# A change to a kernel

A Trainium2 kernel in raw Bass. Each change is traced through the code before it is run; then its result is given, and at the end why.

## The kernel

This version passes the check below. Parts that the changes do not touch are left out, as marked.

~~~python
from contextlib import ExitStack
import concourse.bass as bass
from concourse import mybir
P = 128
F32 = mybir.dt.float32
BF16 = mybir.dt.bfloat16
I32 = mybir.dt.int32
U32 = mybir.dt.uint32
ALU = mybir.AluOpType
ACT = mybir.ActivationFunctionType
AX = mybir.AxisListType.X
MAX = bass.bass_isa.ReduceOp.max
HEADS, HID = 4, 64
FEAT = HEADS * HID
ROW = FEAT + HEADS
WIDE = FEAT + 2 * HEADS
# ... lines 17 to 23 stand in the diff
NOWHERE = -1.0e6
class Chain:
    def __init__(self, eng, sem, start=0):
        self.eng, self.sem, self.start, self.n = eng, sem, start, 0
# ... lines 28 to 31 left out
def pace(eng, n, steps, ring=2):
# ... lines 33 to 36 left out
    def turn(i, c, known):
# ... lines 38 to 49 left out
class Mem:
    taken = []
    def __init__(self, nc, ctx, stage=""):
        self.nc, self.ctx, self.stage = nc, ctx, stage
    def sb(self, name, shape, dt=F32):
        return self.ctx.enter_context(self.nc.sbuf_tensor(self.stage + name, shape, dt))
    def ps(self, name, shape=(P, 512), dt=F32):
        return self.ctx.enter_context(self.nc.psum_tensor(self.stage + name, list(shape), dt))
    def sem(self, name):
        handle = self.nc.alloc_semaphore(name=name)
        Mem.taken.append(handle)
        return handle
# ... lines 62 to 68 left out
        self.N, self.E = n, e
# ... lines 70 to 72 left out
        self.NG = -(-e // GE)
# ... lines 74 to 84 left out
def wait(eng, sem, count):
    if not isinstance(count, int) or count > 0:
        eng.wait_ge(sem, count)
# ... lines 88 to 96 left out
def one(n):
    return bass.ds(n, 1)
def at1(t, n):
    return t[:, bass.ds(n, 1), :].squeeze(1)
def build_constants(nc, M, K, S):
# ... lines 102 to 105 left out
    count = M.sb("count", [P, P])
    part_i = M.sb("part_i", [P, 1], I32)
    part = M.sb("part", [P, 1])
    eps = M.sb("eps", [P, 1])
    real = M.sb("real", [P, 1])
    K.update(ident=ident, ones=ones, zeros=zeros, count=count, part=part, eps=eps, real=real)
# ... lines 112 to 114 left out
        def _(pool):
            pool.memset(ident[:, :], 0.0).then_inc(filled, 1)
            pool.wait_ge(filled, 1)
            pool.affine_select(out=ident[:, :], in_=ident[:, :], compare_op=ALU.not_equal, fill=1.0, base=0,
                               pattern=[[-1, P]], channel_multiplier=1)
            pool.iota(count_i[:, :], pattern=[[1, P]], base=0, channel_multiplier=0)
            pool.iota(part_i[:, :], pattern=[[1, 1]], base=0, channel_multiplier=1).then_inc(counted, 1)
        @block.vector
        def _(dve):
            dve.memset(ones[:, :], 1.0)
            dve.memset(zeros[:, :], 0.0)
            dve.memset(eps[:, :], EPS)
            dve.wait_ge(counted, 1)
            dve.tensor_copy(count[:, :], count_i[:, :])
            dve.tensor_copy(part[:, :], part_i[:, :]).then_inc(counted, 1)
            dve.wait_ge(counted, 2)
            dve.tensor_scalar(real[:, :], part[:, :], float(S.TAIL), None, ALU.is_lt)
def build_edge_tables(nc, M, K, S, src, dst, mod_rows):
    N, E, NG, NT, GT, LAST = S.N, S.E, S.NG, S.NT, S.GT, S.LAST
# ... lines 134 to 139 left out
    spread_ok = M.sb("spread_ok", [1, 1], I32)
    lw = M.sb("lead_w", [GT, NT])
    K.update(src_t=src_t, mod_t=mod_t, win_t=win_t, first_w=first_w, in_first=in_first, in_next=in_next,
             spread_ok=spread_ok, lead_w=lw)
    loaded_d, loaded_s, filled = M.sem("edge_dst_loaded"), M.sem("edge_src_loaded"), M.sem("edge_filled")
    step, rows_ready, padded = M.sem("edge_step"), M.sem("edge_rows_ready"), M.sem("edge_padded")
# ... lines 146 to 148 left out
        T = Mem(nc, scope)
# ... lines 150 to 170 left out
        turn = [T.ps(f"turn{i}") for i in range(2)]
# ... lines 172 to 196 left out
            def _(pool):
                pool.memset(raw_s[:, NT - 1, :], 0).then_inc(filled, 1)
                pool.wait_ge(spread_in, 1)
                pool.partition_all_reduce(widest[:, :], wide[:, :], GT, MAX).then_inc(spread_max, 1)
# ... lines 201 to 239 left out
                    dve.tensor_scalar(in_first[:, g], hi, K["part"][:, 0:1], None, ALU.is_le)
                    dve.tensor_scalar(in_next[:, g], hi, K["part"][:, 0:1], None, ALU.is_gt).then_inc(taken, 1)
# ... lines 242 to 272 left out
def build_any_degrees(nc, M, K, S):
    NG, NW = S.NG, S.NW
    ok = K["spread_ok"]
    built, used, done, step = M.sem("deg_built"), M.sem("deg_used"), M.sem("deg_done"), M.sem("deg_step")
    Q = 4 * CH
    with ExitStack() as scope:
        T = Mem(nc, scope)
# ... lines 280 to 293 left out
                    dve.tensor_copy(cb[:, :], K["count"][:, :])
# ... lines 295 to 328 left out
def build_gcn_input(nc, M, K, S, x, W_gcn, mod_rows):
    N, NW, NWP, TAIL, WB, NB, NG = S.N, S.NW, S.NWP, S.TAIL, S.WB, S.NB, S.NG
    EIGHT = 8
# ... lines 332 to 334 left out
    cleared, w_in, step = M.sem("gi_cleared"), M.sem("gi_weights"), M.sem("gi_step")
# ... lines 336 to 342 left out
        T = Mem(nc, scope)
# ... lines 344 to 348 left out
        stage = T.sb("gi_stage", [P, 2, FEAT])
        xt = T.sb("gi_xt", [P, 2, FEAT])
        mods = T.sb("gi_mods", [P, RING, EIGHT, GE], BF16)
        equal = T.sb("gi_equal", [P, MINE, GE], BF16)
        away = T.sb("gi_away", [P, EIGHT - MINE, GE], BF16)
        same = T.sb("gi_same", [P, EIGHT - MINE, GE], BF16)
        less_p = T.sb("gi_less_p", [P, 1])
        ps_t = [T.ps(f"gi_pt{i}") for i in range(2)]
        ps_o = [T.ps(f"gi_po{i}") for i in range(2)]
# ... lines 358 to 379 left out
                dve.tensor_scalar(less_p[:, :], K["part"][:, :], -1.0, None, ALU.mult)
# ... lines 381 to 409 left out
                        dve.tensor_scalar(equal[:, q, :], mods[:, c % RING, q, :], K["part"][:, 0:1], 0.0,
                                          ALU.is_equal, ALU.add,
                                          accum_out=K["tally"][:, one(EIGHT * o + q)]).then_inc(counted, 1)
# ... lines 413 to 446 left out
            def _(pe):
                pe.wait_ge(w_in, 16)
                linear(pe, K, S, 2, stage, ps_t, xt, ps_o, wg, HID, staged, turned, copied, product, placed)
def build_fast_degrees(nc, M, K, S):
    NG, NW, NT, GT = S.NG, S.NW, S.NT, S.GT
# ... lines 452 to 454 left out
    with ExitStack() as scope:
        T = Mem(nc, scope, "fd_")
        share = T.sb("share", [P, 2, NG])
        at = T.sb("at", [GT, NT, 2, NW])
        next_w = T.sb("next_w", [GT, NT])
        rows = T.sb("rows", [GT, NT, 2, P])
# ... lines 461 to 499 left out
def build_gcn_table(nc, M, K, S, table):
    NW, WB, NB = S.NW, S.WB, S.NB
# ... lines 502 to 504 left out
    with nc.Block() as block:
        @block.vector
        def _(dve):
            link = Chain(dve, step)
            link(dve.tensor_scalar(K["deg"][:, :], K["deg"][:, :], 1.0, 1.0, ALU.add, ALU.max))
            dve.wait_ge(rooted, 1)
            link(dve.reciprocal(dinv[:, :], K["deg"][:, :]))
            for b in range(NB):
                v = feat[:, b * WB:(b + 1) * WB, 0:HID]
                dve.tensor_tensor(v, v, dinv[:, b * WB:(b + 1) * WB].unsqueeze(2).to_broadcast([P, WB, HID]),
                                  ALU.mult).then_inc(placed, 1)
        @block.scalar
        def _(act):
            act.wait_ge(step, 1)
            act.activation(K["deg"][:, :], K["deg"][:, :], ACT.Sqrt).then_inc(rooted, 1)
        @block.sync
        def _(sp):
            for b in range(NB):
                sp.wait_ge(placed, b + 1)
                rows = table[b * WB * P:(b + 1) * WB * P, :].rearrange("(w p) f -> p w f", p=P)
                sp.dma_start(rows, feat[:, b * WB:(b + 1) * WB, 0:HID]).then_inc(stored, 16)
            sp.wait_ge(stored, 16 * NB)
def linear(pe, K, S, parts, stage, ps_t, xt, ps_o, weights, width, staged, turned, copied, product, placed):
    def turn(i, c):
# ... lines 529 to 534 left out
    def multiply(i, c):
# ... lines 536 to 538 left out
        for k in range(parts):
            mm = pe.matmul(ps_o[slot][:, 0:width], xt[:, slot, k * P:k * P + P], weights[:, k, 0:width],
                           start=(k == 0), stop=(k == parts - 1))
        mm.then_inc(product, 1)
    pace(pe, S.NW, [(turn, 1), (multiply, 0)])
# ... lines 544 to 549 stand in the diff
                 logit=T.sb("logit", [P, 2, CH, HEADS]), msg=T.sb("msg", [P, 2, CH, ROW]),
                 ps_near=[T.ps(f"ps_near{i}") for i in range(2)])
# ... lines 552 to 558 stand in the diff
    rows_in = [M.sem(f"{L}rows_in{j}") for j in range(RING)]
    hot_built, summed, added = M.sem(L + "hot_built"), M.sem(L + "summed"), M.sem(L + "added")
    if gat:
        mod_in = [M.sem(f"{L}mod_in{j}") for j in range(RING)]
# ... lines 563 to 590 stand in the diff
            wait(act, near_made, g - 3)
            if j == 0:
                act.load(regs, K["first_w"][0:1, bass.ds(g, RING)])
            w = act.snap(regs[j], min_val=0, max_val=S.NW - 1)
            for side, mask in enumerate(("in_first", "in_next")):
                ins = act.activation(B["tab"][:, j, side, :], K["tab24"][:, bass.ds(w + side, 1), :].squeeze(1),
# ... lines 597 to 611 stand in the diff
            for k in range(CH):
                for side in range(2):
                    mm = pe.matmul(B["ps_near"][b][:, 24 * k:24 * k + 24], B["hot_t"][:, j, k * P:(k + 1) * P],
# ... lines 615 to 637 stand in the diff
            dve.wait_ge(summed, g + 1)
            wait(dve, added, g)
            for side, mask in enumerate(("in_first", "in_next")):
                to = feat[:, bass.ds(w + side, 1), 0:width].squeeze(1)
                ins = dve.scalar_tensor_tensor(out=to, in0=B["ps_sum"][b][:, 0:width],
                                               scalar=K[mask][:, one(g)], in1=to, op0=ALU.mult,
# ... lines 644 to 679 stand in the diff
        G.update(relb=T.sb("relb", [P, CH, P]), hot_t=T.sb("hot_tf", [P, GE]), ps_rel=T.ps("ps_rel"),
                 ps_as=T.ps("ps_as"), asb=T.sb("asb", [P, CH, P]), top=T.sb("top", [P, 1]),
                 masked=T.sb("masked", [P, GE]))
    return G
def any_edges(L, M, K, S, B, G, table, width, gat, maxima=False):
    NG, NW = S.NG, S.NW
    feat = K["feat"]
    names = ("step", "rows_in", "spread", "looked", "weighed", "summed", "window", "begun")
    step, rows_in, spread, looked, weighed, summed, window, begun = [M.sem(L + "any_" + n) for n in names]
# ... lines 689 to 694 left out
    def gather(pool):
        def pair(w, g, n):
            pool.wait_ge(step, STEPS * n + 2)
            pool.sem_inc(begun, 1)
            for k in range(CH):
                pool.indirect_dma_start(B["rows"][:, 0, k, :], None, table,
                                        bass.IndirectOffsetOnAxis(ap=B["idx"][:, 0, k:k + 1], axis=0)
                                        ).then_inc(rows_in, 16)
        pairs(pool, pair)
    def act_program(act):
        def pair(w, g, n):
            act.wait_ge(step, STEPS * n + 9)
            act.activation(B["msg"][:, 0, :, FEAT:ROW], B["logit"][:, 0, :, :], ACT.Exp).then_inc(weighed, 1)
        if gat and not maxima:
            pairs(act, pair)
    def pe_program(pe):
# ... lines 711 to 737 left out
    def dve_program(dve):
        count = K["count"][:, :].unsqueeze(1).to_broadcast([P, CH, P])
        relc = rel[:, :].unsqueeze(2).to_broadcast([P, CH, P])
        def largest(link, w, n):
            link(dve.tensor_scalar(G["hot_t"][:, :], G["ps_rel"][:, :], K["part"][:, 0:1], None, ALU.is_equal))
            link(dve.tensor_scalar(G["hot_t"][:, :], G["hot_t"][:, :], 1.0, 1.0e30, ALU.subtract, ALU.mult))
            dve.wait_ge(rows_in, 64 * n + 64)
# ... lines 745 to 752 left out
        def sums(link, w, n):
            link(dve.tensor_tensor(B["hot"][:, 0, :, :], count, relc, ALU.is_equal))
            if gat:
# ... lines 756 to 761 left out
                dve.wait_ge(rows_in, 64 * n + 64)
                link(dve.tensor_tensor(logit, B["rows"][:, 0, :, FEAT:ROW], near[:, :, 0:HEADS], ALU.add))
# ... lines 764 to 769 left out
                rows = B["rows"][:, 0, :, 0:FEAT].rearrange("p c (h f) -> p c h f", h=HEADS)
# ... lines 771 to 776 left out
        with dve.Fori(0, NW) as w:
            dve.wait_ge(window, w + 1)
            dve.tensor_scalar(win[:, :], win[:, :], 1.0, None, ALU.add).then_inc(window, 1)
            with dve.Fori(0, NG) as g:
# ... lines 781 to 783 left out
                dve.tensor_copy(B["idx"][:, 0, :], at1(K["src_t"], g))
# ... lines 785 to 787 left out
                if gat:
                    link(dve.tensor_copy(G["relb"][:, :, :], relc))
                if maxima:
                    dve.wait_ge(spread, n + 1)
                    largest(link, w, n)
# ... lines 793 to 799 stand in the diff
        G = general_buffers(T, gat)
# ... lines 801 to 807 stand in the diff
            ok = eng.value_load(flag[0:1, 0:1], min_val=0, max_val=1)
            with eng.If(ok != 0):
                one_way(eng)
            if other_way:
                with eng.Else():
                    other_way(eng)
        with nc.Block() as block:
            @block.gpsimd
            def _(pool):
                either(pool, fast["gather"], slow["gather"])
            @block.scalar
            def _(act):
                either(act, fast["act"], slow["act"] if gat else None)
            @block.tensor
            def _(pe):
                either(pe, fast["pe"], slow["pe"])
            @block.vector
            def _(dve):
                dve.tensor_copy(B["count"][:, :], K["count"][:, :]).then_inc(begun, 1)
                dve.wait_ge(begun, 1)
                if gat:
                    dve.tensor_copy(own, K["feat"][:, 0:S.NW, FEAT:ROW]).then_inc(begun, 1)
                    dve.wait_ge(begun, 2)
                    body = K["feat"][:, 0:S.NW, 0:FEAT].rearrange("p w (h f) -> p w h f", h=HEADS)
                    dve.tensor_tensor(body, body, own.unsqueeze(3).to_broadcast([P, S.NW, HEADS, HID]),
# ... lines 833 to 842 stand in the diff
    step, ranged, all_max, selfed = M.sem(L + "att_step"), M.sem(L + "att_ranged"), M.sem(L + "att_max"), M.sem(L + "att_self")
    shift, near = K["shift_src"], K["near_tab"]
    flag = M.sb(L + "flag", [1, 1], I32)
    a_s = feat[:, :, FEAT:ROW]
    a_d = feat[:, :, ROW:WIDE]
    with ExitStack() as scope:
        T = Mem(nc, scope, L + "att_")
        own = T.sb("own_range", [P, 2 * HEADS])
# ... lines 851 to 855 left out
        with nc.Block() as block:
            @block.gpsimd
            def _(pool):
                pool.wait_ge(ranged, 1)
                pool.partition_all_reduce(all_[:, :], own[:, :], P, MAX).then_inc(all_max, 1)
            @block.vector
            def _(dve):
                link = Chain(dve, step)
                by_head = feat[:, 0:NW, FEAT:ROW].rearrange("p w h -> p h w")
                dve.tensor_reduce(own[:, 0:HEADS], by_head, AX, ALU.max)
                link(dve.tensor_reduce(least[:, :], by_head, AX, ALU.min))
                dve.tensor_scalar(own[:, HEADS:2 * HEADS], least[:, :], -1.0, None, ALU.mult).then_inc(ranged, 1)
                dve.wait_ge(all_max, 1)
                dve.tensor_copy(shift[:, :, :], all_[:, 0:HEADS].unsqueeze(1).to_broadcast([P, NWP, HEADS]))
                link(dve.tensor_tensor(span[:, :], all_[:, 0:HEADS], all_[:, HEADS:2 * HEADS], ALU.add))
                dve.tensor_copy(okf[:, 1:2], K["spread_ok"][:, :])
                link(dve.tensor_reduce(widest[:, :], span[:, :], AX, ALU.max))
                link(dve.tensor_scalar(okf[:, 0:1], widest[0:1, :], SAFE, None, ALU.is_le))
                dve.tensor_tensor(flag[:, :], okf[:, 0:1], okf[:, 1:2], ALU.mult)
    with ExitStack() as scope:
        T = Mem(nc, scope, L + "att_")
        B = dict(idx=T.sb("idx", [P, 1, CH], I32), rows=T.sb("rows", [P, 1, CH, ROW]))
        G = general_buffers(T, True)
        own_max = any_edges(L + "max_", M, K, S, B, G, table, ROW, True, maxima=True)
        begun = M.sem(L + "att_begun")
        with nc.Block() as block:
            @block.gpsimd
            def _(pool):
                when(pool, flag, False, own_max["gather"])
            @block.tensor
            def _(pe):
                when(pe, flag, False, own_max["pe"])
            @block.vector
            def _(dve):
                def program(dve):
                    dve.tensor_copy(shift[:, 0:NW, :], feat[:, 0:NW, FEAT:ROW]).then_inc(begun, 1)
                    dve.wait_ge(begun, 1)
                    own_max["dve"](dve)
                when(dve, flag, False, program)
    with ExitStack() as scope:
        T = Mem(nc, scope, L + "att_")
        own_l = T.sb("own_logit", [P, NWP, HEADS])
        own_w = T.sb("own_weight", [P, NWP, HEADS])
        rest = T.sb("tab_rest", [P, NWP, 2 * HEADS])
        part = K["tab24"][:, :, :].rearrange("p w (v s) -> p w v s", s=3)
        with nc.Block() as block:
            @block.scalar
            def _(act):
                act.wait_ge(step, 9)
                act.activation(own_w[:, :, :], own_l[:, :, :], ACT.Exp).then_inc(selfed, 1)
# ... lines 906 to 931 left out
        def _(sp):
            with nc.allow_non_contiguous_dma(reason="a layer's few parameters down the partitions"):
                for n, params in enumerate(layers):
                    for j, x in enumerate(params):
                        kf = min(x.shape[0], P)
                        kp = x.shape[0] // kf
                        sp.dma_start(cols[0:kf, n, j, 0:kp], x.rearrange("(k p) -> p k", p=kf)
                                     ).then_inc(K["cols_in"], 16)
# ... lines 940 to 944 left out
def norm_programs(T, M, K, S, L, layer, F, gat):
    NW, TAIL = S.NW, S.TAIL
    feat = K["feat"]
    KP = 1 if F <= P else 2
    KF = F // KP
    GW = 512 // (KP * P)
    NT = -(-NW // GW)
# ... lines 952 to 957 left out
    both = T.sb("both", [P, KP, 2])
# ... lines 959 to 965 left out
    def dve_program(dve, between=None):
# ... lines 967 to 1009 left out
        dve.sem_inc(ready, 1)
    def act_program(act):
        if layer == 0:
            act.wait_ge(K["cols_in"], K["cols_all"])
        for t in range(NT):
            v = feat[0:KF, windows(t), 0:KP * P]
            n = v.shape[1]
            ps = ps_t[t % 2][0:KF, 0:n * KP * P].rearrange("p (w f) -> p w f", w=n)
            act.wait_ge(turned, t + 1)
            if gat:
                act.copy(v, ps).then_inc(copied, 1)
            else:
                act.activation(v, ps, ACT.Relu, bias=bias).then_inc(copied, 1)
        act.wait_ge(step, 2)
        act.activation(std[0:KF, :], both[0:KF, :, 1], ACT.Sqrt, bias=K["eps"][0:KF, 0:1]).then_inc(rooted, 1)
        act.wait_ge(ready, 1)
    def pe_program(pe, between=None):
        for t in range(NT):
# ... lines 1028 to 1030 left out
            for j, n in enumerate(range(ws.start, ws.stop)):
                for k in range(KP):
                    at = (j * KP + k) * P
# ... lines 1034 to 1038 left out
    return dict(dve=dve_program, act=act_program, pe=pe_program, scale=scale, shift=shift, ps=ps_t, copied=copied,
                turns=NT)
def build_layer_input(nc, L, M, K, S, layer, F, elu, W, a_src, a_dst, table):
    NW = S.NW
    feat = K["feat"]
    KP = 1 if F <= P else 2
    KF = F // KP
    QW = 4
    NQ = -(-NW // QW)
    SLOTS = 3
    WS = S.WB // 2
    NSEND = NW // WS
# ... lines 1051 to 1056 stand in the diff
        scale, shift = norm["scale"], norm["shift"]
        w = T.sb("w", [P, KP, WIDE])
        wt = T.sb("w_turned", [P, 2, F])
        heads = T.sb("heads", [P, 2, 2 * HEADS])
        shf = T.sb("shf", [P, SLOTS, QW, KP * P])
        ex = T.sb("ex", [P, SLOTS, QW, KP * P])
        stage = T.sb("stage", [P, SLOTS, QW, KP * P])
        ps_o = [T.ps(f"po{i}") for i in range(4)]
# ... lines 1065 to 1072 left out
        with nc.Block() as block:
            @block.sync
            def _(sp):
                sp.dma_start(w[0:KF, :, 0:FEAT], W.rearrange("(k p) f -> p k f", p=KF)).then_inc(w_in, 16)
                sp.wait_ge(cleared, 1)
                with nc.allow_non_contiguous_dma(reason="a head's 64 values down the partitions"):
                    for h in range(HEADS):
                        rows = slice(HID * (h % 2), HID * (h % 2) + HID)
                        for q, a in enumerate((a_src, a_dst)):
                            col = q * HEADS + h
                            sp.dma_start(heads[rows, h // 2, col:col + 1],
                                         a[h:h + 1, :].rearrange("a f -> f a")).then_inc(w_in, 16)
                for b in range(NSEND):
                    sp.wait_ge(placed, (b + 1) * WS)
                    rows = table[b * WS * P:(b + 1) * WS * P, :].rearrange("(w p) f -> p w f", p=P)
                    sp.dma_start(rows, feat[:, b * WS:(b + 1) * WS, 0:ROW]).then_inc(stored, 16)
                sp.wait_ge(stored, 16 * NSEND)
# ... lines 1090 to 1095 stand in the diff
                    dve.wait_ge(made, n)
                    dve.tensor_copy(out, src).then_inc(got, 1)
                def weights():
                    for j in range(2):
                        for k in range(KP):
                            n = j * KP + k
                            widen(n + 1, ps_w[:, 0:KF], wt[:, j, k * KF:(k + 1) * KF], wt_made, wt_got)
# ... lines 1103 to 1105 left out
                def line(q):
                    to = shf if elu else stage
                    if elu:
                        wait(dve, staged, q - (SLOTS - 1))
                    elif q >= SLOTS:
                        dve.wait_ge(product, last(q - SLOTS))
# ... lines 1112 to 1118 left out
                def unite(q):
                    dve.wait_ge(shifted, q + 1)
                    dve.wait_ge(clipped, q + 1)
                    if q >= SLOTS:
                        dve.wait_ge(product, last(q - SLOTS))
                    dve.tensor_tensor(some(stage, q), some(ex, q), some(shf, q), ALU.max).then_inc(staged, 1)
                turns(NQ, [(clip, 0), (line, 1), (unite, 0)] if elu else [(line, 0)])
            @block.scalar
            def _(act):
                norm["act"](act)
                def expo(q):
                    wait(act, staged, q - (SLOTS - 1))
                    for k in range(KP):
                        ins = act.activation(some(ex, q, k), feat[:, four(q), k * P:(k + 1) * P], ACT.Exp,
                                             scale=scale[:, k:k + 1], bias=shift[:, k:k + 1])
                    ins.then_inc(exped, 1)
                def place(q):
                    for n in range(four(q).start, four(q).stop):
                        act.wait_ge(product, n + 1)
                        act.activation(feat[:, n, 0:WIDE], ps_o[n % 4][:, 0:WIDE], ACT.Copy).then_inc(placed, 1)
                turns(NQ, ([(expo, 2)] if elu else []) + [(place, 0)])
            @block.tensor
            def _(pe):
                def weights():
# ... lines 1143 to 1149 left out
                    pe.wait_ge(wt_got, 2 * KP)
                    for k in range(KP):
                        wait(pe, wa_got, k)
                        for j in range(2):
                            mm = pe.matmul(ps_a[0:KF, 0:2 * HEADS], wt[:, j, k * KF:(k + 1) * KF], heads[:, j, :],
                                           start=(j == 0), stop=(j == 1))
# ... lines 1156 to 1168 stand in the diff
    table0 = nc.dram_tensor("gcn_table", (S.NW * P, HID), F32).ap()
    build_constants(nc, M, K, S)
    load_columns(nc, M, K, S, [gcn] + [g[3:6] for g in gats] + [ffn[0:2]])
    K["feat"] = M.sb("feat", [P, S.NWP, WIDE])
    with ExitStack() as scope:
        T = Mem(nc, scope)
# ... lines 1175 to 1177 left out
        build_edge_tables(nc, T, K, S, src, dst, mod_rows)
        K["dinv"] = T.sb("dinv", [P, S.NW])
        with ExitStack() as part:
            D = Mem(nc, part)
            K["deg"] = D.sb("deg", [P, S.NW])
            K["tally"] = D.sb("tally", [P, S.NG])
            build_any_degrees(nc, D, K, S)
# ... lines 1185 to 1198 stand in the diff
    feat = K["feat"]
    QW = 4
    NQ = -(-NW // QW)
    BQ = 4
    NB = -(-NQ // BQ)
    HALF = NW // 2
    SLOTS = 3
# ... lines 1206 to 1212 left out
    x_in = [M.sem(f"ffi_x_in{j}") for j in range(SLOTS)]
    with ExitStack() as scope:
        T = Mem(nc, scope, "ffi_")
# ... lines 1216 to 1224 left out
        tiny = T.sb("tiny", [P, 1])
        wr = T.sb("wr", [P, 2, EX])
        brb = T.sb("brb", [P, EX])
# ... lines 1228 to 1233 stand in the diff
            return four(q).stop - four(q).start
        def pairs(q):
            return [(w, min(w + 2, NW)) for w in range(four(q).start, four(q).stop, 2)]
        def batch(b):
            return slice(b * BQ * QW, min((b + 1) * BQ * QW, NW))
        def x_count(q):
            return 16 * (q // SLOTS + 1 + (four(q).stop == NW))
        with nc.Block() as block:
            @block.sync
            def _(sp):
                sp.dma_start(brb[:, :], br.rearrange("(a f) -> a f", a=1).to_broadcast([P, EX])).then_inc(params, 16)
                sp.dma_start(wr[:, :, :], Wr.rearrange("(k p) e -> p k e", p=P)).then_inc(params, 16)
                sp.wait_ge(cleared, 1)
                def load(q):
                    wait(sp, taken, 2 * (q - SLOTS + 1))
                    w0, w1 = four(q).start, min(four(q).stop, NW - 1)
                    sp.dma_start(xr[:, q % SLOTS, 0:w1 - w0, :],
                                 x[w0 * P:w1 * P, :].rearrange("(w p) f -> p w f", p=P)).then_inc(x_in[q % SLOTS], 16)
                    if four(q).stop == NW:
                        sp.dma_start(xr[0:TAIL, q % SLOTS, count(q) - 1, :], x[(NW - 1) * P:N, :]).then_inc(x_in[q % SLOTS], 16)
                def store(q):
                    sp.wait_ge(normed, q + 1)
                    rows = z_rows[four(q).start * P:four(q).stop * P, :].rearrange("(w p) f -> p w f", p=P)
                    sp.dma_start(rows, z[:, q % Z, 0:count(q), :]).then_inc(stored[q % Z], 16)
                turns(NQ, [(load, BQ + 2 + SLOTS), (store, 0)])
                for j in range(Z):
                    wait(sp, stored[j], 16 * len(range(j, NQ, Z)))
# ... lines 1261 to 1266 stand in the diff
                norm["dve"](dve)
                link = Chain(dve, step)
                def unite(q):
                    s, n = q % SLOTS, count(q)
# ... lines 1271 to 1274 left out
                def join(q):
                    dve.wait_ge(x_in[q % SLOTS], x_count(q))
                    for i, (w0, w1) in enumerate(pairs(q)):
                        n = 2 * q + i
                        dve.wait_ge(back, n + 1)
                        ps = ps_b[n % 2][:, 0:(w1 - w0) * FEAT].rearrange("p (w f) -> p w f", f=FEAT)
# ... lines 1281 to 1285 left out
                def spread(q):
# ... lines 1287 to 1294 left out
                    dve.sem_inc(varied, 1)
# ... lines 1296 to 1314 left out
            def _(act):
                norm["act"](act)
                def expo(q):
                    s, n = q % SLOTS, count(q)
                    wait(act, back, min(2 * (q - SLOTS + 1), -(-NW // 2)))
# ... lines 1320 to 1323 left out
                def positive(q):
                    s, n = q % SLOTS, count(q)
                    wait(act, united, q - SLOTS + 1)
# ... lines 1327 to 1344 left out
                act.wait_ge(cleared, 1)
                turns(NQ, [(expo, 3), (positive, 2), (roots, -1), (copies, -BQ - 2)])
            @block.tensor
            def _(pe):
# ... lines 1349 to 1354 stand in the diff
                        n = 2 * q + i
                        wait(pe, taken, n - 1)
                        for w in range(w0, w1):
                            for k in range(2):
                                at = (w - w0) * FEAT + k * P
                                mm = pe.transpose(ps_b[n % 2][:, at:at + P],
# ... lines 1361 to 1366 stand in the diff
                        wait(pe, copied, 2 * (q - 1) + k + 1)
                        for j in range(count(q)):
# ... lines 1369 to 1374 stand in the diff
                        at = w % HALF * EX
                        for k in range(2):
                            mm = pe.matmul(ps_l[w // HALF][:, at:at + EX], zt[:, k, j, :], wr[:, k, :],
                                           start=(k == 0), stop=(k == 1))
                        mm.then_inc(scored, 1)
                turns(NQ, [(send_back, 1), (turn, -BQ - 1), (score, -BQ - 2)])
def build_routing(nc, M, K, S, W1):
    NW, EX, NS = S.NW, S.EX, S.NS
    HALF = NW // 2
    HD, up_all = S.HD, K["up_all"]
    names = "counted step tri_in both_in sums_in matched built used token_in apart weighed w1_in".split()
    counted, step, tri_in, both_in, sums_in, matched, built, used, token_in, apart, weighed, w1_in = [
        M.sem("route_" + n) for n in names]
    with ExitStack() as scope:
        T = Mem(nc, scope, "route_")
# ... lines 1390 to 1395 left out
        both = T.sb("both", [P, NW, EX])
        own = T.sb("own", [P, NW, EX])
# ... lines 1398 to 1442 left out
            def _(act):
                act.wait_ge(apart, 1)
                act.activation(ge[:, :], diff[:, :], ACT.Exp).then_inc(weighed, 1)
                def scales(i, b):
                    w = RING * i + b
                    act.wait_ge(matched, w + 1)
                    act.activation(hot_p[:, b, :, :], hot[:, b, :, :], ACT.Copy, scale=K["part"][:, 0:1])
                    for n in range(2):
                        ins = act.activation(hot_w[:, b, n, :], hot[:, b, n, :], ACT.Copy,
                                             scale=num[:, one(w + (NW * n + 1))])
                    ins.then_inc(built, 1)
                pace(act, NW, [(scales, 0)], RING)
            @block.sync
            def _(sp):
                for e in range(EX):
                    sp.dma_start(up_all[:, e, 0:2 * HD].rearrange("p (k h) -> p k h", k=2),
                                 W1[e].rearrange("(k p) h -> p k h", p=P)).then_inc(w1_in, 16)
                sp.wait_ge(w1_in, 16 * EX)
            @block.gpsimd
            def _(pool):
                pool.iota(num_i[:, :], pattern=[[1, NUM]], base=0, channel_multiplier=0).then_inc(counted, 1)
# ... lines 1464 to 1488 left out
                dve.tensor_scalar(tri[:, :], K["count"][:, :], K["part"][:, 0:1], None, ALU.is_gt).then_inc(tri_in, 1)
# ... lines 1490 to 1552 left out
                link(dve.tensor_scalar(gap_row[:, :], num[:, 0:NS], float(P), K["part"][:, 0:1], ALU.mult, ALU.add))
# ... lines 1554 to 1562 left out
def build_experts(nc, M, K, S, b1, W2, b2, z_rows, y_rows):
    EX, HD, NS = S.EX, S.HD, S.NS
    HB = HD // P
    with ExitStack() as scope:
        T = Mem(nc, scope, "ffn_")
# ... lines 1568 to 1572 left out
        idx = T.sb("idx", [P, RING], I32)
        row = T.sb("row", [P, RING], I32)
# ... lines 1575 to 1588 left out
            def _(sp):
                sp.dma_start(b1r[:, :], b1.rearrange("e (k p) -> (e k) p", p=P)).then_inc(b1_in, 16)
                for e in range(EX):
                    sp.dma_start(w2[:, e, :, :], W2[e].rearrange("(k p) f -> p k f", p=P)).then_inc(w2_in, 16)
                    sp.dma_start(b2b[:, e, :], b2[e:e + 1, :].to_broadcast([P, FEAT])).then_inc(w2_in, 16)
# ... lines 1594 to 1702 left out
def build_combine(nc, M, K, S, y_rows, out):
    N, NW, TAIL = S.N, S.NW, S.TAIL
# ... lines 1705 to 1709 left out
        T = Mem(nc, scope, "mix_")
        rows = T.sb("rows", [P, RING, 2, 2, FEAT])
        with nc.Block() as block:
            @block.sync
            def _(sp):
                def load(i, c):
                    t = RING * i + c
                    wait(sp, added, 2 * (t - (RING - 1)))
                    for n in range(2):
                        sp.dma_start(rows[:, c, n, :, :], y_rows[bass.ds(n * NW * P + t * 2 * P, 2 * P), :].rearrange(
                            "(w p) f -> p w f", p=P)).then_inc(loaded[c], 16)
                pace(sp, NW // 2, [(load, 0)], RING)
# ... lines 1722 to 1737 left out
            def _(act):
                with act.Fori(0, NW // 2 - 1) as t:
                    act.wait_ge(added, 2 * t + 2)
                    act.dma_start(out[bass.ds(t * 2 * P, 2 * P), :].rearrange("(w p) f -> p w f", p=P),
                                  feat[:, bass.ds(t * 2, 2), 0:FEAT]).then_inc(stored, 16)
                act.wait_ge(added, NW)
                act.dma_start(out[(NW - 2) * P:(NW - 1) * P, :], feat[:, NW - 2, 0:FEAT]).then_inc(stored, 16)
                act.dma_start(out[(NW - 1) * P:N, :], feat[0:TAIL, NW - 1, 0:FEAT]).then_inc(stored, 16)
                act.wait_ge(stored, 16 * (NW // 2 + 1))
def build(nc, x, src, dst, gnn, ffn, out):
    W_gcn, b_gcn, g0, beta0, W1, a_src1, a_dst1, b1, g1, beta1, W2, a_src2, a_dst2, b2, g2, beta2 = gnn
    gamma, beta, Wr, br, F1, c1, F2, c2 = ffn
    S = Shapes(x.shape[0], src.shape[0], Wr.shape[1], F1.shape[2])
    z_rows = nc.dram_tensor("z_rows", (S.NW * P, FEAT), F32).ap()
    y_rows = nc.dram_tensor("y_rows", ((2 * S.NW + S.NS) * P, FEAT), F32).ap()
    with ExitStack() as ctx:
        M, K = Mem(nc, ctx), {}
# ... lines 1755 to 1790 left out
~~~

## The check

Each version is built for the chip and then run in the instruction-level simulator with its race detector on. The run must end, and the outputs must be finite and agree with the reference within bounds. A version can fail by a data race, a semaphore race, a deadlock, NaN or inf, wrong values, a read of memory that it has not written, or a refusal by the build. The simulator fills memory that was never written with NaN and refuses most reads of bytes that still belong to an earlier tile.

## Change 1, to the kernel above

~~~diff
--- before.py
+++ after.py
@@ -17,7 +17,10 @@
 CH = 4
 GE = CH * P
 RING = 4
+AHEAD, AT = 16, 2
+BURST = P // AHEAD
 PREP = 8
+FILLERS = 4
 SLOPE = 0.2
 EPS = 1e-5
 SAFE = 60.0
@@ -544,6 +547,7 @@
 def edge_buffers(T, width, gat):
     B = dict(count=T.ps("count", (P, P)), idx=T.sb("idx", [P, RING, CH], I32), rows=T.sb("rows", [P, RING, CH, width]),
              hot=T.sb("hot", [P, RING, CH, P]), ps_sum=[T.ps(f"ps_sum{i}") for i in range(2)])
+    B.update(ahead=T.sb("ahead", [P, 2, width]), ahead_idx=T.sb("ahead_idx", [1, 2, P], I32))
     if gat:
         B.update(mod=T.sb("mod", [P, RING, GE], BF16), hot_t=T.sb("hot_t", [P, RING, GE], BF16),
                  tab=T.sb("tab", [P, RING, 2, 24], BF16), near=T.sb("near", [P, 2, CH, 2 * HEADS]),
@@ -552,7 +556,7 @@
     return B
 def weights(B, b):
     return B["weight"][b][:, 0:CH * HEADS].rearrange("p (c h) -> p c h", c=CH)
-def fast_edges(L, M, K, S, B, table, mod_rows, width, gat):
+def fast_edges(L, M, K, S, B, src, table, mod_rows, width, gat):
     NG = S.NG
     feat = K["feat"]
     idx_staged, begun = M.sem(L + "idx_staged"), M.sem(L + "begun")
@@ -563,28 +567,74 @@
         tab_staged, near_made = M.sem(L + "tab_staged"), M.sem(L + "near_made")
         logit_step, weighed, msg_made = M.sem(L + "logit_step"), M.sem(L + "weighed"), M.sem(L + "msg_made")
     rows_used = msg_made if gat else summed
+    pushed, ahead_free = M.sem(L + "pushed"), M.sem(L + "ahead_free")
+    def landed(i, c):
+        turn, rest = CH * AHEAD // RING, CH * (c // RING + 1)
+        if c % RING == AT % RING and not (isinstance(i, int) and AHEAD * i + c < AHEAD + AT):
+            turn, rest = turn - 1, rest - (c // AHEAD + (c % AHEAD >= AT) - 1)
+        return 16 * turn * i + 16 * rest
+    def ahead(i, c):
+        return c % AHEAD == AT and not (isinstance(i, int) and AHEAD * i + c < AHEAD)
+    idx_in = [M.sem(f"{L}ahead_idx_in{b}") for b in range(2)]
+    ahead_in = [M.sem(f"{L}ahead_in{b}") for b in range(2)]
     def gather(pool):
         def group(i, c):
-            g = RING * i + c
+            j, g = c % RING, AHEAD * i + c
             pool.wait_ge(idx_staged, g + 1)
             wait(pool, rows_used, g - 3)
             pool.sem_inc(begun, 1)
-            for k in range(CH):
-                pool.indirect_dma_start(B["rows"][:, c, k, :], None, table,
-                                        bass.IndirectOffsetOnAxis(ap=B["idx"][:, c, k:k + 1], axis=0)
-                                        ).then_inc(rows_in[c], 16)
-        pace(pool, NG, [(group, 0)], RING)
-    def send_mods(sp):
-        def group(i, c):
-            g = RING * i + c
+            for k in range(CH - ahead(i, c)):
+                pool.indirect_dma_start(B["rows"][:, j, k, :], None, table,
+                                        bass.IndirectOffsetOnAxis(ap=B["idx"][:, j, k:k + 1], axis=0)
+                                        ).then_inc(rows_in[j], 16)
+        pace(pool, NG, [(group, 0)], AHEAD)
+    def send(sp):
+        regs = [sp.alloc_register(f"{L}sp_row{r}") for r in range(BURST)]
+        own = AT % RING
+        count = (NG - 1 - AT) // AHEAD
+        def known(n):
+            return not isinstance(n, int) or n < count
+        def mods(i, c):
+            j, g = c % RING, 2 * AHEAD * i + c
             wait(sp, hot_built, g - 3)
-            sp.dma_start(B["mod"][:, c, :], mod_rows[one(g), :].to_broadcast([P, GE])).then_inc(mod_in[c], 16)
-        pace(sp, NG, [(group, 0)], RING)
+            sp.dma_start(B["mod"][:, j, :], mod_rows[one(g), :].to_broadcast([P, GE])
+                         ).then_inc(mod_in[j], 16)
+        def bring(i, c):
+            n, b = 2 * i + c // AHEAD, c // AHEAD % 2
+            if c % AHEAD == 0 and known(n):
+                at = (AHEAD * n + AHEAD + AT) * GE + (CH - 1) * P
+                sp.dma_start(B["ahead_idx"][0:1, b, :], src[bass.ds(at, P)].rearrange("(a e) -> a e", a=1)
+                             ).then_inc(idx_in[b], 16)
+        def fetch(i, c):
+            n, b, part = 2 * i + c // AHEAD, c // AHEAD % 2, c % AHEAD
+            if not known(n):
+                return
+            if part == 0:
+                wait(sp, pushed, 16 * (n - 1))
+                sp.sem_inc(ahead_free, 1)
+                sp.wait_ge(idx_in[b], 16 * (i + c // AHEAD // 2 + 1))
+                sp.sem_inc(ahead_free, 1)
+            sp.load(regs, B["ahead_idx"][0:1, b, part * BURST:(part + 1) * BURST])
+            for r in range(BURST):
+                p = part * BURST + r
+                row = sp.snap(regs[r], min_val=0, max_val=S.N - 1)
+                sp.dma_start(B["ahead"][p:p + 1, b, :], table[bass.ds(row, 1), :]).then_inc(ahead_in[b], 16)
+        def push(i, c):
+            n, b = 2 * i + c // AHEAD, c // AHEAD % 2
+            if c % AHEAD == AT - 1 and known(n):
+                sp.wait_ge(ahead_in[b], 16 * P * (i + c // AHEAD // 2 + 1))
+                sp.sem_inc(ahead_free, 1)
+                wait(sp, rows_used, AHEAD * n + (AHEAD + AT - 3))
+                sp.dma_start(B["rows"][:, own, CH - 1, :], B["ahead"][:, b, :]).then_inc(pushed, 16)
+        pace(sp, NG, ([(mods, 0)] if gat else []) + [(bring, AHEAD), (fetch, 0), (push, -AHEAD)], 2 * AHEAD)
     def act_program(act):
         regs = [act.alloc_register(f"{L}act_w{j}") for j in range(RING)]
         def stage(i, c):
-            j, g = c % RING, RING * i + c
-            wait(act, rows_in[j], 64 * (i + c // RING))
+            j, g = c % RING, AHEAD * i + c
+            used = c - RING
+            wait(act, rows_in[j], landed(i, used))
+            if ahead(i, used):
+                wait(act, pushed, 16 * (i + used // AHEAD))
             act.copy(B["idx"][:, j, :], at1(K["src_t"], g)).then_inc(idx_staged, 1)
             if not gat:
                 return
@@ -597,15 +647,15 @@
                                      ACT.Copy, scale=K[mask][:, one(g)])
             ins.then_inc(tab_staged, 1)
         def weigh(i, c):
-            g = RING * i + c
+            g = AHEAD * i + c
             act.wait_ge(logit_step, 4 * g + 4)
             wait(act, summed, g - 1)
             act.activation(weights(B, c % 2), B["logit"][:, c % 2, :, :], ACT.Exp)
             act.activation(B["msg"][:, c % 2, :, FEAT:ROW], B["logit"][:, c % 2, :, :], ACT.Exp).then_inc(weighed, 1)
-        pace(act, NG, [(weigh, 2), (stage, RING + 2)] if gat else [(stage, RING)], RING)
+        pace(act, NG, [(weigh, 2), (stage, RING + 2)] if gat else [(stage, RING)], AHEAD)
     def pe_program(pe):
         def look(i, c):
-            j, g, b = c % RING, RING * i + c, c % 2
+            j, g, b = c % RING, AHEAD * i + c, c % 2
             pe.wait_ge(hot_built, g + 1)
             pe.wait_ge(tab_staged, g + 1)
             wait(pe, logit_step, 4 * (g - 2) + 1)
@@ -615,23 +665,25 @@
                                    B["tab"][:, j, side, :], start=(side == 0), stop=(side == 1))
             mm.then_inc(near_made, 1)
         def total(i, c):
-            j, g, b = c % RING, RING * i + c, c % 2
+            j, g, b = c % RING, AHEAD * i + c, c % 2
             if gat:
                 pe.wait_ge(msg_made, g + 1)
             else:
                 pe.wait_ge(hot_built, g + 1)
-                pe.wait_ge(rows_in[j], 64 * (i + c // RING + 1))
+                pe.wait_ge(rows_in[j], landed(i, c))
+                if ahead(i, c):
+                    pe.wait_ge(pushed, 16 * (i + c // AHEAD))
             wait(pe, added, g - 1)
             for k in range(CH):
                 rhs = B["msg"][:, b, k, :] if gat else B["rows"][:, j, k, :]
                 mm = pe.matmul(B["ps_sum"][b][:, 0:width], B["hot"][:, j, k, :], rhs, start=(k == 0),
                                stop=(k == CH - 1))
             mm.then_inc(summed, 1)
-        pace(pe, NG, [(total, 1), (look, 3)] if gat else [(total, 0)], RING)
+        pace(pe, NG, [(total, 1), (look, 3)] if gat else [(total, 0)], AHEAD)
     def dve_program(dve):
         regs = [dve.alloc_register(f"{L}dve_w{j}") for j in range(RING)]
         def add(i, c):
-            g, b = RING * i + c, c % 2
+            g, b = AHEAD * i + c, c % 2
             if c % RING == 0:
                 dve.load(regs, K["first_w"][0:1, bass.ds(g, RING)])
             w = dve.snap(regs[c % RING], min_val=0, max_val=S.NW - 1)
@@ -644,36 +696,38 @@
                                                op1=ALU.add)
             ins.then_inc(added, 1)
         def hots(i, c):
-            j, g = c % RING, RING * i + c
+            j, g = c % RING, AHEAD * i + c
             wait(dve, summed, g - 3)
             if gat:
                 wait(dve, near_made, g - 3)
-                dve.wait_ge(mod_in[j], 16 * (i + c // RING + 1))
+                dve.wait_ge(mod_in[j], 16 * (AHEAD // RING * i + c // RING + 1))
                 dve.tensor_scalar(B["hot_t"][:, j, :], B["mod"][:, j, :], K["part"][:, 0:1], None, ALU.is_equal)
             dve.tensor_tensor(B["hot"][:, j, :, :], B["count"][:, :].unsqueeze(1).to_broadcast([P, CH, P]),
                               at1(K["mod_t"], g).unsqueeze(2).to_broadcast([P, CH, P]),
                               ALU.is_equal).then_inc(hot_built, 1)
         def logits(i, c):
-            j, g, b = c % RING, RING * i + c, c % 2
+            j, g, b = c % RING, AHEAD * i + c, c % 2
             near, logit = B["near"][:, b, :, :], B["logit"][:, b, :, :]
             dve.wait_ge(near_made, g + 1)
             link = Chain(dve, logit_step, 4 * g)
             link(dve.tensor_reduce(near, B["ps_near"][b][:, 0:24 * CH].rearrange("p (c v s) -> p c v s", c=CH, s=3),
                                    AX, ALU.add))
-            dve.wait_ge(rows_in[j], 64 * (i + c // RING + 1))
+            dve.wait_ge(rows_in[j], landed(i, c))
+            if ahead(i, c):
+                dve.wait_ge(pushed, 16 * (i + c // AHEAD))
             link(dve.tensor_tensor(logit, B["rows"][:, j, :, FEAT:ROW], near[:, :, 0:HEADS], ALU.add))
             link(dve.scalar_tensor_tensor(out=logit, in0=logit, scalar=SLOPE, in1=logit, op0=ALU.mult, op1=ALU.max))
             dve.tensor_tensor(logit, logit, near[:, :, HEADS:2 * HEADS], ALU.subtract).then_inc(logit_step, 1)
         def messages(i, c):
-            j, g, b = c % RING, RING * i + c, c % 2
+            j, g, b = c % RING, AHEAD * i + c, c % 2
             dve.wait_ge(weighed, g + 1)
             rows = B["rows"][:, j, :, 0:FEAT].rearrange("p c (h f) -> p c h f", h=HEADS)
             out = B["msg"][:, b, :, 0:FEAT].rearrange("p c (h f) -> p c h f", h=HEADS)
             w = weights(B, b).unsqueeze(3).to_broadcast([P, CH, HEADS, HID])
             dve.tensor_tensor(out, rows, w, ALU.mult).then_inc(msg_made, 1)
         steps = [(messages, 1), (add, -1), (logits, 2), (hots, 3)] if gat else [(add, 0), (hots, 3)]
-        pace(dve, NG, steps, RING)
-    return dict(gather=gather, send_mods=send_mods, act=act_program, pe=pe_program, dve=dve_program)
+        pace(dve, NG, steps, AHEAD)
+    return dict(gather=gather, send=send, act=act_program, pe=pe_program, dve=dve_program)
 def general_buffers(T, gat):
     G = dict(rel=T.sb("rel", [P, CH]), win=T.sb("win_now", [P, 1]))
     if gat:
@@ -793,7 +847,7 @@
                 else:
                     sums(link, w, n)
     return dict(gather=gather, act=act_program, pe=pe_program, dve=dve_program)
-def build_edges(nc, L, M, K, S, table, mod_rows, width, gat, flag):
+def build_edges(nc, L, M, K, S, src, table, mod_rows, width, gat, flag):
     with ExitStack() as scope:
         T = Mem(nc, scope, L)
         B = edge_buffers(T, width, gat)
@@ -801,7 +855,7 @@
         if gat:
             B["weight"] = [G["ps_rel"], G["ps_as"]]
             own = T.ps("ps_own")[:, 0:S.NW * HEADS].rearrange("p (w h) -> p w h", h=HEADS)
-        fast = fast_edges(L, M, K, S, B, table, mod_rows, width, gat)
+        fast = fast_edges(L, M, K, S, B, src, table, mod_rows, width, gat)
         slow = any_edges(L, M, K, S, B, G, table, width, gat)
         begun = M.sem(L + "self_messages")
         def either(eng, one_way, other_way):
@@ -833,10 +887,9 @@
                                       ALU.mult).then_inc(begun, 1)
                     dve.wait_ge(begun, 3)
                 either(dve, fast["dve"], slow["dve"])
-            if gat:
-                @block.sync
-                def _(sp):
-                    either(sp, fast["send_mods"], None)
+            @block.sync
+            def _(sp):
+                either(sp, fast["send"], None)
 def build_attention(nc, L, M, K, S, table):
     NW, NWP, NG = S.NW, S.NWP, S.NG
     feat = K["feat"]
@@ -1051,6 +1104,7 @@
     sems = "w_in cleared wt wt_got wa wa_got shifted exped clipped staged product placed stored".split()
     (w_in, cleared, wt_made, wt_got, wa_made, wa_got, shifted, exped, clipped, staged, product, placed,
      stored) = [M.sem(f"{L}in_{n}") for n in sems]
+    padded = M.sem(f"{L}in_padded")
     with ExitStack() as scope:
         T = Mem(nc, scope, L + "in_")
         norm = norm_programs(T, M, K, S, L, layer, F, elu)
@@ -1090,6 +1144,10 @@
             @block.gpsimd
             def _(pool):
                 pool.memset(heads[:, :, :], 0.0).then_inc(cleared, 1)
+                if KF < P:
+                    pool.wait_ge(cleared, 1)
+                    pool.memset(w[KF:P, :, :], 0.0)
+                    pool.memset(stage[KF:P, :, :, :], 0.0).then_inc(padded, 1)
             @block.vector
             def _(dve):
                 def widen(n, src, out, made, got):
@@ -1156,13 +1214,15 @@
                         mm.then_inc(wa_made, 1)
                 norm["pe"](pe, weights)
                 pe.wait_ge(wa_got, KP)
+                if KF < P:
+                    pe.wait_ge(padded, 1)
                 for q in range(NQ):
                     pe.wait_ge(staged if elu else shifted, q + 1)
                     for j, n in enumerate(range(four(q).start, four(q).stop)):
                         wait(pe, placed, n - 3)
                         for k in range(KP):
-                            mm = pe.matmul(ps_o[n % 4][:, 0:WIDE], stage[0:KF, q % SLOTS, j, k * P:(k + 1) * P],
-                                           w[0:KF, k, 0:WIDE], start=(k == 0), stop=(k == KP - 1))
+                            mm = pe.matmul(ps_o[n % 4][:, 0:WIDE], stage[:, q % SLOTS, j, k * P:(k + 1) * P],
+                                           w[:, k, 0:WIDE], start=(k == 0), stop=(k == KP - 1))
                         mm.then_inc(product, 1)
 def build_gnn(nc, M, K, S, x, src, dst, W_gcn, gcn, gats, ffn):
     mod_rows = nc.dram_tensor("mod_rows", (S.NG, GE), BF16).ap()
@@ -1185,14 +1245,14 @@
             build_gcn_input(nc, D, K, S, x, W_gcn, mod_rows)
             build_fast_degrees(nc, D, K, S)
             build_gcn_table(nc, D, K, S, table0)
-        build_edges(nc, "gcn_", T, K, S, table0, mod_rows, HID, False, K["spread_ok"])
+        build_edges(nc, "gcn_", T, K, S, src, table0, mod_rows, HID, False, K["spread_ok"])
         for n, (W, a_src, a_dst, bias, gamma, beta) in enumerate(gats):
             L = f"gat{n}_"
             table = nc.dram_tensor(L + "table", (S.NW * P, ROW), F32).ap()
             build_layer_input(nc, L, T, K, S, n, W.shape[0], n > 0, W, a_src, a_dst, table)
             Mem.clear_signals(nc)
             flag = build_attention(nc, L, T, K, S, table)
-            build_edges(nc, L, T, K, S, table, mod_rows, ROW, True, flag)
+            build_edges(nc, L, T, K, S, src, table, mod_rows, ROW, True, flag)
         Mem.clear_signals(nc)
 def build_ffn_input(nc, M, K, S, x, Wr, br, z_rows):
     N, NW, TAIL, EX = S.N, S.NW, S.TAIL, S.EX
@@ -1228,6 +1288,7 @@
         ps_b = [T.ps(f"pb{i}") for i in range(2)]
         ps_z = norm_ps
         ps_l = [T.ps(f"pl{i}") for i in range(2)]
+        filler, ps_f = T.sb("filler", [P, 512], BF16), T.ps("pf")
         def four(q):
             return slice(q * QW, min((q + 1) * QW, NW))
         def count(q):
@@ -1261,6 +1322,7 @@
             @block.gpsimd
             def _(pool):
                 pool.memset(tiny[:, :], EPS * EPS)
+                pool.memset(filler[:, :], 0.0)
                 pool.memset(xr[:, :, :, :], 0.0).then_inc(cleared, 1)
             @block.vector
             def _(dve):
@@ -1349,6 +1411,10 @@
                 norm["pe"](pe)
                 pe.wait_ge(norm["copied"], norm["turns"])
                 pe.wait_ge(params, 32)
+                pe.wait_ge(cleared, 1)
+                def fill():
+                    for _ in range(FILLERS):
+                        pe.matmul(ps_f[:, :], filler[:, 0:P], filler[:, :], start=True, stop=True)
                 def send_back(q):
                     pe.wait_ge(united, q + 1)
                     for i, (w0, w1) in enumerate(pairs(q)):
@@ -1361,6 +1427,7 @@
                                                   ex[:, q % SLOTS, w - four(q).start, k * P:(k + 1) * P],
                                                   K["ident"][:, :])
                         mm.then_inc(back, 1)
+                    fill()
                 def turn(q):
                     pe.wait_ge(normed, q + 1)
                     for k in range(2):
@@ -1369,6 +1436,7 @@
                             mm = pe.transpose(ps_z[k][:, j * P:(j + 1) * P], z[:, q % Z, j, k * P:(k + 1) * P],
                                               K["ident"][:, :])
                         mm.then_inc(turned, 1)
+                    fill()
                 def score(q):
                     pe.wait_ge(copied, 2 * q + 2)
                     for j, w in enumerate(range(four(q).start, four(q).stop)):
~~~

### Trace

1. Hunks in order.
- Constants `AHEAD=16, AT=2, BURST=8, FILLERS=4`.
- `edge_buffers`: `ahead` [P,2,width] F32 and `ahead_idx` [1,2,P] I32, about 3.1 KB per partition.
- `fast_edges`: takes `src`; new semaphores `pushed`, `ahead_free`, `idx_in[2]`, `ahead_in[2]`; `landed` replaces the 64-per-turn counts; every `pace` ring goes to 16, the sync queue's to 32; `send` replaces `send_mods`, also without `gat`.
- `build_layer_input`: `padded`, zeros in partitions KF..P of `w` and `stage`, matmuls over all 128 rows.
- `build_ffn_input`: `filler` (1 KB), bank `pf`, dummy matmuls, a PE wait on `cleared`.

2. Which chunks leave Pool? `range(CH - ahead(i, c))` drops k=3 where c%16=2 and the group is not 2: groups 18, 34, 50. For batch n the sync queue serves group 16n+18. `count = (NG - 1 - AT) // AHEAD`: 16n+18 <= NG-1 gives n < (NG-3)//16, the same number. The two agree.

3. Does `landed` match? Slot 0, i=1, c=0 (group 16): 256+64=320 = 16·4·5 groups (0,4,8,12,16). Slot 2, group 14 static: 16·4·4=256, nothing dropped. Group 18 as i=1,c=2: turn 15, rest 4-(0+1-1)=4, so 240+64=304 = 16·(20-1). Group 34 as i=2,c=2: 480+64=544 = 16·(36-2), with groups 18 and 34 each one short. Group 30 as i=1,c=14: 240+16·16=496 = 16·(32-1). With an overhanging c=18, i=1 (group 34): rest 20-(1+1-1)=19, 240+304=544 again. Exact.

4. Does the `pushed` count match? `16 * (i + c // AHEAD)`: group 18 waits 16, group 34 waits 32. DVE waits before `logits`, the later `messages` follows on the same engine, and in the GCN layer PE waits before `total`. Act's `stage` uses `used = c - RING`, so group 22 waits for group 18's push. All readers of chunk 3 are covered.

5. Order on the sync queue. With leads 16, 0, -16, turn t runs `bring(t+16)`, `fetch(t)`, `push(t-16)`. Fetch n fills turns 16n..16n+15; push n has index 16n+1 and falls at turn 16n+17, after all 16 parts. At that turn fetch n+1 parts 0 and 1 are already issued, into the other half b. Fetch n+1 part 0 waits `16 * (n+1-1)`, pushes 0..n-1, all issued earlier. No cycle there.

6. Can push n block something it needs? It waits `rows_used` >= 16n+15, that is group 16n+14 consumed, the previous holder of slot 2. Mods issued by then reach 16n+17. Group 16n+14 needs only its mods, Pool's gather and DVE/Act/PE work at earlier turns; Act's first wait for push n is `stage(16n+22)` at turn 16n+16, after `weigh(16n+14)` at turn 16n+12. No deadlock follows. In the GCN layer `rows_used` is `summed`, with the same arithmetic.

7. Is `ahead[b]` rewritten while push n-2 reads it? Part 0 of fetch n waits `16 * (n - 1)`, which includes push n-2, and the Trainium skill's DMA page says the full increment means the data has landed. `ahead_in[b]`: 128 rows of 16 = 2048 per batch; push n=2i-1 (c=-15) computes b=1 and i+(-1)+1=i batches, right for n=1,3,..; n=2i gives i+1, right. Fetch n+2 adds to that semaphore only after push n has waited on the same queue, so no intermediate value is mixed. `pushed` is shared by successive pushes, but push n+1 waits for group 16n+30 to be used, and slot 2 passed through group 18's consumption and its wait first.

8. `ahead_idx[b]`: bring n is issued at turn 16n-16, the last `sp.load` of fetch n-2 at turn 16n-17, with DMAs that use the loaded registers between. The DMA is issued behind those uses in one program, so the load has delivered. `idx_in` counts i+1 per half, with bring n+2 after fetch n's wait. Closed by the register consumption, though the detector's view of a register load is not shown.

9. Does the direct read of `src` give the same indices as `src_t[:, g, 3]`? The address is `g*GE + 3*P + p`. The layout of `src_t` comes from left-out lines; `hot_t[:, j, k*P:(k+1)*P]` fed by `mod_rows` rows of GE shows edge k·P+p for the destination side, which agrees. dtype I32 on the sync queue needs no cast if `src` is int32; those lines are not printed.

10. Ends of the loop. `pace`'s body is left out. In a dynamic trip `known` is taken as true; the bring with c=32 needs 32i+50 < NG, while a loop bounded by index 32i+47 < NG would fall short only for NG mod 32 in 16..18. A partial last group at NG-1 ≡ 2 mod 16 would read past `src`. NG is not printed, so this stays a small open risk. Dynamic i of 0 would already break `wait(..., g-3)`, so the first round is static and `ahead`'s guard works.

11. Other ring changes. c%2 and c%4 survive 16. DVE waits `mod_in` 16·(4i+c//4+1): group 18 is the fifth use of slot 2, 16·(4+0+1)=80. `first_w` loads fall at c%4==0, as before. `regs` of 8 and `snap` per row are legal in form; register limits are not stated. The sync queue in the GCN layer runs under `either` with `K["spread_ok"]`, already written.

12. Layer input, F=64: `w[KF:P]` and `stage[KF:P]` are zeroed by Pool, the second with `padded`, which PE waits on. Each Q7 takes its instructions in order, so the second's completion covers the first. Rows 0..63 come from the existing loads and copies. The helper `some` is left out; the former 0:KF matmul and `feat[0:KF...]` suggest it stops at KF. Zeros add zero. With KF=128 neither memset nor wait is built.

13. FFN filler: `filler` is zeroed before `xr`, whose memset raises `cleared`, and PE waits it. Output 512 fp32 is exactly one bank, written only by PE and never read; PE matmuls land in issue order by the PSUM page. Banks: two from norm, two `pb`, two `pl`, one `pf` make seven of eight on the printed lines; the left-out lines 1216-1224 could hold others.

14. Weighing. Every count traced agrees and no printed line gives a fault. The riskiest access is the push into `rows[:, 2, 3, :]`, closed by `wait(sp, rows_used, AHEAD * n + (AHEAD + AT - 3))` and the readers' `pushed` waits. Remaining doubt: loop ends in `pace`, the `src_t` layout, and space. The forecast is a pass.

Verdict before the run: it passes the check (chance of passing: 72 in 100).

### Result

The version passed the check. It also gave the right result on a Trainium2 chip.

## Why change 1 passed

A near version failed with a data race:

~~~text
RaceCondition: Serialization hazard (Pool instruction with Q7 core 0 writing SBUF partitions 64-79 then Pool instruction with Q7 core 4 writing SBUF partitions 64-79): the earlier instruction is Pool instruction #1653 and engine Pool is only synchronized with Pool instructions through #1651 when the current instruction issues; two Q7 cores both reading, or both writing, the same 16 SBUF partitions at the same time can corrupt data and hang the Pool engine (seen on trn2 hardware). Make the Pool engine wait for the earlier instruction's completion before it issues the current one.
Earlier instruction:
[cut]
~~~

From that version to this one:

~~~diff
--- before.py
+++ after.py
@@ -1105,4 +1105,5 @@
     (w_in, cleared, wt_made, wt_got, wa_made, wa_got, shifted, exped, clipped, staged, product, placed,
      stored) = [M.sem(f"{L}in_{n}") for n in sems]
+    padded = M.sem(f"{L}in_padded")
     with ExitStack() as scope:
         T = Mem(nc, scope, L + "in_")
@@ -1143,8 +1144,9 @@
             @block.gpsimd
             def _(pool):
+                pool.memset(heads[:, :, :], 0.0).then_inc(cleared, 1)
                 if KF < P:
+                    pool.wait_ge(cleared, 1)
                     pool.memset(w[KF:P, :, :], 0.0)
-                    pool.memset(stage[KF:P, :, :, :], 0.0)
-                pool.memset(heads[:, :, :], 0.0).then_inc(cleared, 1)
+                    pool.memset(stage[KF:P, :, :, :], 0.0).then_inc(padded, 1)
             @block.vector
             def _(dve):
@@ -1213,5 +1215,6 @@
                 norm["pe"](pe, weights)
                 pe.wait_ge(wa_got, KP)
-                pe.wait_ge(cleared, 1)
+                if KF < P:
+                    pe.wait_ge(padded, 1)
                 for q in range(NQ):
                     pe.wait_ge(staged if elu else shifted, q + 1)
~~~

The layer input could most easily have broken on Pool. For F=64, `pool.memset(w[KF:P, :, :], 0.0)` and the `stage` memset start at partition 64, so Q7 core 0 writes 64-79. `pool.memset(heads[:, :, :], 0.0)` starts at 0, so core 4 writes 64-79. The buffers differ, but the message's rule counts partitions: two cores writing the same 16 partitions need a wait for the earlier instruction's completion.

The near version issued `w`, `stage`, then `heads`, with nothing between. Its message fits: core 0 first, core 4 second, Pool synchronized only through #1651. The earlier instruction #1653 is likely the `stage` memset and the later one the `heads` memset; the message as printed names neither.

Here `heads` comes first, with `.then_inc(cleared, 1)`, and `pool.wait_ge(cleared, 1)` stands before the other two. Those both start at `KF`, so each core keeps its own partitions. The GPSIMD page supports using the semaphore: a write counts as complete when the data has landed, and program order does not hold one core back for another.

Since `cleared` now rises before the padding is written, PE's wait moves to `padded`, raised by the last memset. The sync queue still waits `cleared` before loading `heads`.

The trace in hindsight. The forecast was right. The trace counted the gather and push semaphores soundly, but it did not examine the place that the near run shows to be fragile: step 12 checks `w` and `stage` against PE, yet neither mentions the `heads` memset nor quotes `pool.wait_ge(cleared, 1)`, and step 14 names the push as riskiest. Its counts hold: 304 and 544 in step 3, 2048 in step 7, 80 in step 11. Steps 9, 10, 12 and 13 rested partly on left-out lines: the `src_t` layout, `pace`, `some` and other PSUM banks. For the tested shapes, the result settles the loop ends, space, registers and the detector's view in step 8; it does not settle other values of NG.

To carry over. When Pool memsets with different start partitions are added beside one another, work out from each start which Q7 core writes each 16 partitions, and look for a completion wait where the cores differ, even if the buffers are disjoint. If the order of the memsets changes, check that each consumer's semaphore still covers the one it needs.
